# A change to a kernel

A Trainium2 kernel in raw Bass. Each change is traced through the code before it is run; then its result is given, and at the end why.

## The inputs

From the reference program:

~~~python
kernel_name = 'mk_adaln_d1_jaxref_r4_cf4cc1'
~~~

The reference program's inputs, by name, type and shape:

~~~text
L0_attn_x: float32 [4, 2048, 256]
L0_attn_Wq: float32 [256, 256]
L0_attn_Wk: float32 [256, 256]
L0_attn_Wv: float32 [256, 256]
L0_attn_Wo: float32 [256, 256]
L0_ffn_norm_gamma: float32 [256]
L0_ffn_slot_norm_gamma: float32 [256]
L0_ffn_slot_embeds: float32 [8, 128, 256]
L0_ffn_w1: float32 [8, 256, 1024]
L0_ffn_b1: float32 [8, 1024]
L0_ffn_w2: float32 [8, 1024, 256]
L0_ffn_b2: float32 [8, 256]
L0_c: float32 [4, 256]
L0_wmod: float32 [256, 1536]
~~~

## The kernel

This version passes the check below. Parts that the changes do not touch are left out, as marked.

~~~python
import concourse.bass as bass
from concourse import mybir
from contextlib import ExitStack
import numpy as np
B, T, D = 4, 2048, 256
H, HD = 16, 16
P = 128
NT = T // P
NC = 4
CH = T // NC
KD = D // P
E, S, HID = 8, 128, 1024
M = E * S
JH = HID // P
PARTS = 3
PROWS = PARTS * HD
# ... lines 17 to 19 left out
NMX = 3
# ... lines 21 to 25 left out
HG = 4
NG = H // HG
NK = NG * NC
# ... lines 29 to 31 left out
STEPS = [(k, j) for k in range(NK) for j in range(steps_of_chunk(k))]
NSTEP = len(STEPS)
FIRST_STEP = [STEPS.index((k, 0)) for k in range(NK)]
LAST_STEP = [FIRST_STEP[k] + steps_of_chunk(k) - 1 for k in range(NK)]
# ... lines 36 to 38 left out
UNITS = []
# ... lines 40 to 43 left out
SU = len(UNITS)
FIRST_UNIT = [[u[0] for u in UNITS].index(s) for s in range(NSTEP)]
LAST_UNIT = [FIRST_UNIT[s + 1] - 1 if s + 1 < NSTEP else SU - 1 for s in range(NSTEP)]
# ... lines 47 to 56 left out
MAXES = []
# ... lines 58 to 63 left out
MU = len(MAXES)
ROWS_AT = [next(m for m, x in enumerate(MAXES) if x[0] == k and x[2] == "rows") for k in range(NK)]
LAST_MAX = [max(m for m, x in enumerate(MAXES) if x[0] == k and x[2] != "rows") for k in range(NK)]
FIRST_MAX = [next(m for m, x in enumerate(MAXES) if x[0] == k) for k in range(NK)]
FIRST_WITH_MAXES = 7
EARLY = FIRST_MAX[2]
# ... lines 70 to 86 stand in the diff
def after_units(last, behind):
    out = {}
    for i, u in enumerate(last):
        out.setdefault(u + behind, []).append(i)
    return out
LAST_UNIT_OF_CHUNK = [LAST_UNIT[LAST_STEP[k]] for k in range(NK)]
WEIGH_AFTER = after_units(LAST_UNIT, WEIGH_BEHIND)
EVAC_AFTER = after_units(LAST_UNIT_OF_CHUNK, EVAC_BEHIND)
TURN_AFTER = after_units(LAST_UNIT_OF_CHUNK, TURN_BEHIND)
# ... lines 96 to 103 stand in the diff
    ALU, ACT, AX = mybir.AluOpType, mybir.ActivationFunctionType, mybir.AxisListType
    x1_park = nc.dram_tensor("x1_park", (B, P, NT * D), f32, kind="Internal").ap()
    q_park = nc.dram_tensor("q_parts", (PROWS, H, T), bf16, kind="Internal").ap()
    k_park = nc.dram_tensor("k_parts", (PROWS + PARTS, H, T), bf16, kind="Internal").ap()
    mod_park = nc.dram_tensor("modulation", (B, 4 * D), f32, kind="Internal").ap()
    nc.disable_value_cache = True
    ctx = ExitStack()
    with ctx:
        def sb(name, shape, dt=f32):
            return ctx.enter_context(nc.sbuf_tensor(name, shape, dt))
        def sem(name):
            return ctx.enter_context(nc.semaphore(name))
        snT = sb("snT", [P, KD, M])
        wqkT = sb("wqkT", [P, KD, 4, P])
        wvT = sb("wvT", [P, KD, D])
        woT = sb("woT", [P, KD, D])
# ... lines 120 to 122 left out
        ident = sb("ident", [P, P])
        identb = sb("identb", [P, P], bf16)
        maskTb = sb("maskTb", [P, HG, P], bf16)
# ... lines 126 to 128 left out
        gam16 = sb("gam16", [P, D])
        b1T = sb("b1T", [P, E * JH])
        siluT = sb("siluT", [P, KD, B])
# ... lines 132 to 152 left out
        R2 = sb("R2", [P, 16384])
        R3 = sb("R3", [P, 4104])
        R4 = sb("R4", [P, 4096])
        def view(r, a, n, dt=f32):
            v = r[:, a:a + n]
            return v if dt == f32 else v.bitcast(dt)
        kst = [view(R1, 8192 * i, 4096, bf16).rearrange("p (h t) -> p h t", h=HG) for i in range(2)]
        qst = [view(R1, 8192 * i + 4096, 4096, bf16).rearrange("p (h t) -> p h t", h=HG) for i in range(2)]
        Eb = [view(R2, 2048 * i, 2048).rearrange("p (h t) -> p h t", h=HG) for i in range(ESLOTS)]
        vall = view(R2, 8192, NT * H * VC).rearrange("p (t h c) -> p t h c", t=NT, h=H)
        outT = [view(R2, 12800 + 512 * i, 512) for i in range(2)]
        otok = view(R4, 0, 4096).rearrange("p (t d) -> p t d", d=D)
# ... lines 165 to 171 stand in the diff
        rope_rest = [v[:, 0:512].bitcast(bf16) for v in rope]
        rope_parts = [v[:, 1024:2048].bitcast(bf16).rearrange("p (x t) -> p x t", t=CH) for v in rope]
        OT = view(R3, 0, 4096).rearrange("p (k t) -> p k t", k=KD)
# ... lines 175 to 189 left out
        pw = view(R2, 0, 2048).rearrange("p (w r d) -> p w r d", w=4, r=2)
        pse = view(R2, 2048, 2048).rearrange("p (e d) -> p e d", e=E)
        wmod_sb = view(R2, 4096, 3072).rearrange("p (k n) -> p k n", k=KD)
        psg = view(R2, 7168, 256)
        pb1 = view(R2, 7424, 128)
# ... lines 195 to 201 stand in the diff
        gate_sign = view(R1, 13312, 512).rearrange("p (n d) -> p n d", d=D)
        gate_mag = view(R1, 13824, 512).rearrange("p (n d) -> p n d", d=D)
        ps = ctx.enter_context(nc.psum_tensor("ps", [P, 8, 512], f32))
        dumped = ps[:, 6:8, :].rearrange("p n t -> p (n t)")
# ... lines 206 to 212 stand in the diff
        s_zero = sem("zeros_made")
        s_pt = sem("prologue_pe_done")
        s_pe_ = sem("prologue_evacuated")
# ... lines 216 to 219 left out
        s_mrow = sem("modulation_rows_ready")
        s_mpark = sem("modulation_rows_parked")
        s_modl = sem("modulation_of_batch_loaded")
        s_id = sem("bf16_identity_and_masks_ready")
        s_pss = sem("slot_squares_summed")
        s_psd = sem("slot_norms_ready")
        s_sn = sem("slot_embeddings_scaled")
# ... lines 227 to 233 left out
        s_rab = sem("rope_products_ready")
        s_rr = sem("roped_ready")
# ... lines 236 to 242 stand in the diff
        s_vf = sem("v_evacuated")
        s_vone = sem("value_ones_preset")
        s_ld = [sem(f"group_loaded{i}") for i in range(2)]
        s_bias = [sem(f"max_rows_loaded{i}") for i in range(3)]
        s_mx = sem("max_block_in_psum")
        s_mxf = sem("max_block_reduced")
        s_nm = sem("negmax_parts_ready")
        s_st = sem("score_unit_in_psum")
# ... lines 251 to 293 left out
        s_out = sem("out_stored")
        s_dvb = sem("dve_own")
        s_own_nm = sem("negmax_step")
# ... lines 297 to 304 stand in the diff
            sp.dma_start(ident[:, :], ident_in).then_inc(s_w, 16)
            sp.dma_start(pc[0:B, :], cond).then_inc(s_w, 16)
            def load_x(b):
# ... lines 308 to 329 stand in the diff
                    for qk in range(2):
                        i = 2 * c + qk
# ... lines 332 to 348 stand in the diff
                def load_bias(k):
                    g, c = divmod(k, NC)
                    sp.wait_ge(s_mxf, b * MU + (ROWS_AT[k] + 1 + NMX))
                    for h in range(HG):
                        sp.dma_start(qst[g % 2][KROWS:BROWS, h, c * CH:(c + 1) * CH],
                                     nrow[4 * PARTS * h:4 * PARTS * (h + 1), k % 3, :]).then_inc(s_bias[k % 3], 16)
                for k in range(NK):
                    load_bias(k)
                    if k == 0:
# ... lines 358 to 370 stand in the diff
                    sp.wait_ge(s_x1, b * 8 + 2 * c + 2)
                    sp.dma_start(x1_park[b, :, 1024 * c:1024 * c + 1024],
# ... lines 373 to 380 left out
                sp.dma_start(b2b, b2.rearrange("(o e) d -> o e d", o=1).to_broadcast([P, E, D])).then_inc(s_b2, 16)
# ... lines 382 to 393 left out
            sp.wait_ge(s_out, B * 16 * NC)
            sp.wait_ge(s_park, B * 16 * NC)
        @block.tensor
        def _(pe):
            mm, tr = nc.tensor.matmul, nc.tensor.transpose
# ... lines 399 to 404 left out
            last.then_inc(s_pt, 1)
# ... lines 406 to 408 left out
            last.then_inc(s_pt, 1)
            pe.wait_ge(s_pe_, 2)
            pe.wait_ge(s_wm, 16)
            for q in range(4):
                for f in range(KD):
                    mm(ps[:, 4, P + q * B:P + q * B + B], wmod_sb[:, f, q * P:(q + 1) * P], siluT[:, f, :],
# ... lines 415 to 424 stand in the diff
                    if c:
                        pe.wait_ge(s_te, b * 24 + 2 * c + k - 1)
                    for r in range(4):
                        last = tr(ps[:, 6 + k, r * P:(r + 1) * P], xh[:, 4 * c + r, k * P:(k + 1) * P], ident[:, :])
                    last.then_inc(s_tp, 1)
            def project(b, i):
                c, qk = divmod(i, 2)
                if qk == 0:
                    pe.wait_ge(s_te, b * 24 + 2 * c + 2)
                if c:
# ... lines 435 to 440 stand in the diff
                                  hT[:, k, c * CH:(c + 1) * CH], start=k == 0, stop=k == 1)
                last.then_inc(s_qk, 1)
            def max_unit(b, m):
                k, h, kind, r, kc = MAXES[m]
                g, c = divmod(k, NC)
                bank = NST + m % NMX
                if m == FIRST_MAX[k]:
                    if g == 0:
# ... lines 449 to 457 stand in the diff
                def kt(i, n):
                    return kst[g % 2][0:KROWS, h, i * P:(i + n) * P]
                if kind == "rows":
                    pe.wait_ge(s_nm, b * NK + (k + 1))
                    last = tr(ps[0:PARTS * HG * 4, bank, 0:P // 2].bitcast(bf16),
# ... lines 463 to 477 left out
            def combine(b, n):
# ... lines 479 to 485 left out
                for e in range(E):
                    last = mm(ps[:, 6 + n % 2, 0:D + 1], EcT[:, e, n * P:(n + 1) * P], eo[:, e, :],
                              start=e == 0, stop=e == E - 1)
                last.then_inc(s_cm, 1)
            for c in range(NC):
# ... lines 491 to 509 stand in the diff
                def values(i):
                    if i >= 2:
                        pe.wait_ge(s_vf, b * 8 + i - 1)
                    elif i == 0:
# ... lines 514 to 520 stand in the diff
                            last = mm(ps[:, 6 + i % 2, r * D:(r + 1) * D], hT[:, k, t * P:(t + 1) * P], wvT[:, k, :],
                                      start=k == 0, stop=k == 1)
                    last.then_inc(s_v, 1)
                def score_unit(u):
# ... lines 525 to 529 left out
                    if u >= NST:
                        pe.wait_ge(s_ex, b * SU + (u + 1 - NST))
# ... lines 532 to 539 left out
                    last.then_inc(s_st, 1)
                def weigh(s):
# ... lines 542 to 544 left out
                    if j == 0:
                        if k:
                            pe.wait_ge(s_ev, b * NK + k)
                        else:
                            pe.wait_ge(s_vone, b + 1)
                    pe.wait_ge(s_ex, b * SU + (LAST_UNIT[s] + 1))
# ... lines 551 to 554 left out
                def output_transposes(k):
                    pe.wait_ge(s_ev, b * NK + (k + 1))
                    if k:
                        pe.wait_ge(s_on, b * NK + k)
# ... lines 559 to 561 left out
                m = EARLY
                for i in range(8):
                    values(i)
                    while m < values_by(i):
# ... lines 566 to 571 stand in the diff
                    while m < MAXES_BY[u]:
                        max_unit(b, m)
# ... lines 574 to 590 left out
                pe.wait_ge(s_on, (b + 1) * NK)
                pe.wait_ge(s_ex, (b + 1) * SU)
# ... lines 593 to 703 left out
                    for n in range(NT):
                        combine(b, n)
# ... lines 706 to 721 stand in the diff
            for w in range(2):
                for k in range(KD):
                    last = nc.scalar.copy(wqkT[:, k, 2 * w:2 * w + 2, :].rearrange("p r t -> p (r t)"),
                                          ps[:, w, k * 256:(k + 1) * 256])
            last.then_inc(s_pe_, 1)
            act.wait_ge(s_pt, 2)
            nc.scalar.copy(siluT[:, :, :].rearrange("p k b -> p (k b)"), ps[:, 4, 0:KD * B]).then_inc(s_pe_, 1)
# ... lines 729 to 731 left out
            def modulated(b, c):
                for k in range(KD):
                    act.wait_ge(s_tp, b * 24 + 2 * c + k + 1)
                    A(hT[:, k, c * CH:(c + 1) * CH], ps[:, 6 + k, :], ACT.Identity, bias=modcol[:, k, b:b + 1],
                      scale=modcol[:, 2 + k, b:b + 1]).then_inc(s_te, 1)
# ... lines 737 to 766 stand in the diff
                    nc.scalar.copy(vall[:, 2 * i:2 * i + 2, :, 0:HD],
                                   ps[:, 6 + i % 2, :].rearrange("p (t h d) -> p t h d", t=2, h=H)).then_inc(s_vf, 1)
                def evacuate(k):
                    act.wait_ge(s_pvq, b * NSTEP + (LAST_STEP[k] + 1))
# ... lines 771 to 782 stand in the diff
                for c in range(NC):
                    for k in range(KD):
                        act.wait_ge(s_tp, b * 24 + 8 + 2 * c + k + 1)
                        nc.scalar.copy(OT[:, k, c * CH:(c + 1) * CH], ps[:, k, :]).then_inc(s_te, 1)
# ... lines 787 to 798 left out
                def xnT_chunk(c):
                    act.wait_ge(s_pj, b * 8 + 2 * c + 2)
                    for k in range(KD):
                        act.wait_ge(s_tp, b * 24 + 16 + 2 * c + k + 1)
                        nc.scalar.copy(xnT[:, k, c * CH:(c + 1) * CH], ps[:, k, :]).then_inc(s_te, 1)
                def logits_tile(n):
                    act.wait_ge(s_L, b * 16 + n + 1)
                    buf = 4 + 2 * (n % 2)
                    nc.scalar.copy(L[:, n, :], ps[:, buf:buf + 2, :].rearrange("p n t -> p (n t)")).then_inc(s_Lc, 1)
# ... lines 808 to 820 left out
                def turned_logits(v):
                    act.wait_ge(s_lt, b * 32 + v + 1)
                    c, e = divmod(v, E)
                    nc.scalar.copy(EcT[:, e, c * CH:(c + 1) * CH], ps[:, 2 + v % 2, :]).then_inc(s_ltc, 1)
# ... lines 825 to 835 left out
                def broadcast(i):
                    act.wait_ge(s_bc, b * 8 + i + 1)
                    if i < 2:
                        dst = negMb[:, i * 512:(i + 1) * 512]
                    elif i < 6:
                        dst = negcb[:, (i - 2) * 512:(i - 1) * 512]
                    else:
                        dst = rdb[:, (i - 6) * 512:(i - 5) * 512]
# ... lines 844 to 886 left out
                def store(c):
                    act.wait_ge(s_o, b * 16 + 4 * c + 4)
                    act.dma_start(ob[:, 4 * c:4 * c + 4, :], x1[:, 4 * c:4 * c + 4, :]).then_inc(s_out, 16)
# ... lines 890 to 903 left out
        def _(pool):
            G = nc.gpsimd
            G.memset(pones[0:PARTS * H, :], 1.0).then_inc(s_one, 1)
            G.memset(zerosb[:, :], 0.0).then_inc(s_zero, 1)
# ... lines 908 to 926 stand in the diff
                    pool.wait_ge(s_cm, b * NT)
                G.memset(vall[:, :, :, HD:VC], 1.0).then_inc(s_vone, 1)
                for c in range(NC):
                    pool.wait_ge(s_h0, b * 4 + c + 1)
                    v = xn[:, 4 * c:4 * c + 4, :]
                    G.tensor_tensor(out=v, in0=v, in1=modb[:, 1:2, :].to_broadcast([P, 4, D]),
                                    op=ALU.add).then_inc(s_h1, 1)
                pool.wait_ge(s_be, b * 8 + 2)
                for n in range(2, NT, 3):
                    G.tensor_tensor(out=L[:, n, :], in0=L[:, n, :], in1=negMb, op=ALU.add).then_inc(s_edg, 1)
# ... lines 937 to 939 left out
        def _(dve):
            V = nc.vector
            n_own = [0]
            def link(ins):
                n_own[0] += 1
                ins.then_inc(s_dvb, 1)
                dve.wait_ge(s_dvb, n_own[0])
# ... lines 947 to 953 left out
            V.tensor_tensor(out=pc[0:B, :], in0=pc[0:B, :], in1=psq[0:B, :], op=ALU.mult).then_inc(s_silu, 1)
            def statistics(src, c, done):
# ... lines 956 to 962 left out
                last.then_inc(done, 1)
# ... lines 964 to 975 left out
            def products(b, i):
                c, qk = divmod(i, 2)
# ... lines 978 to 995 stand in the diff
                if kind == "rows":
                    if k >= 3:
                        dve.wait_ge(s_bias[k % 3], (b * BIAS_USES[k % 3] + k // 3) * 64)
                    dve.wait_ge(s_mx, b * MU + (m + 1))
                    V.tensor_copy(nrow[:, k % 3, :], ps[0:PARTS * HG * 4, bank, 0:P // 2].bitcast(bf16)).then_inc(s_mxf, 1)
                    return
                of = pm[:, k % 2, h]
                dve.wait_ge(s_mx, b * MU + (m + 1))
                mx = lambda o, i: V.tensor_reduce(o, i, AX.X, ALU.max)
                if kind == "diag":
                    last = mx(of[:, :, 0], ps[:, bank, :].rearrange("p (r t) -> p r t", t=P))
                elif kind == "odd":
                    mx(of[:, 1, 1:2], ps[:, bank, 0:P])
                    last = mx(of[:, 3, 1:2], ps[:, bank, P:4 * P])
                elif kind == "even":
                    last = mx(of[:, 2, 1:2], ps[:, bank, 0:2 * P])
                else:
                    last = mx(of[:, r, 2 + kc:3 + kc], ps[:, bank, :])
                last.then_inc(s_mxf, 1)
                if m in LAST_MAX:
                    negmax(b, k)
            def negmax(b, k):
                dve.wait_ge(s_mxf, b * MU + (LAST_MAX[k] + 1 + NMX))
                V.tensor_reduce(negm[:, :, :], pm[:, k % 2, :, :, 0:2 + k % NC], AX.X, ALU.max, negate=True).then_inc(s_own_nm, 1)
                at = 4 * (b * NK + k)
                dve.wait_ge(s_own_nm, at + 1)
                V.tensor_copy(negp[:, :, 0, :], negm[:, :, :]).then_inc(s_own_nm, 1)
                dve.wait_ge(s_own_nm, at + 2)
                V.tensor_tensor(out=negr[:, :, :], in0=negm[:, :, :], in1=negp[:, :, 0, :], op=ALU.subtract).then_inc(s_own_nm, 1)
                dve.wait_ge(s_own_nm, at + 3)
                V.tensor_copy(negp[:, :, 1, :], negr[:, :, :]).then_inc(s_own_nm, 1)
                dve.wait_ge(s_own_nm, at + 4)
                V.tensor_tensor(out=negp[:, :, 2, :], in0=negr[:, :, :], in1=negp[:, :, 1, :], op=ALU.subtract).then_inc(s_nm, 1)
            for c in range(NC):
                ln1_statistics(0, c)
            ln1_norm(0)
            dve.wait_ge(s_modp, 1)
# ... lines 1033 to 1041 stand in the diff
            link(V.tensor_scalar(mag, mag, 0.25, None, ALU.max))
            V.scalar_tensor_tensor(out=gates, in0=sign, scalar=-1.0, in1=mag, op0=ALU.add, op1=ALU.mult).then_inc(s_mrow, 1)
            dve.wait_ge(s_tab, 32)
            products(0, 0)
            products(0, 1)
            remainder(0, 0)
# ... lines 1048 to 1058 stand in the diff
            link(V.tensor_scalar(rnorm[:, 0:E], rnorm[:, 0:E], float(D) ** 0.5, None, ALU.mult))
            for e in range(E):
# ... lines 1061 to 1075 stand in the diff
                    dve.wait_ge(s_own_rd, b * NK + (k + 1))
                    V.tensor_tensor(out=otok[:, 4 * c:4 * c + 4, HG * HD * g:HG * HD * (g + 1)].rearrange("p t (h d) -> p t h d", h=HG),
                                    in0=src[:, :, :, 0:HD], in1=rden[:, :, :].unsqueeze(3).to_broadcast([P, 4, HG, HD]),
                                    op=ALU.mult).then_inc(s_on, 1)
# ... lines 1080 to 1083 left out
                for u in range(SU):
# ... lines 1085 to 1087 left out
                    for k in GATHER_AFTER.get(u, ()):
                        gather(k)
                        if k == NC:
                            dve.wait_ge(s_modl, (b + 1) * 16)
                            V.tensor_tensor(out=wogT[:, :, :], in0=woT[:, :, :], in1=modb[:, 0:1, :].to_broadcast([P, KD, D]),
                                            op=ALU.mult).then_inc(s_wog, 1)
                gather(NK - 1)
                dve.wait_ge(s_xr, b * 16 + 16)
                def ln2(c):
                    for i in (2 * c, 2 * c + 1):
                        dve.wait_ge(s_pj, b * 8 + i + 1)
                        v = xres[:, 2 * i:2 * i + 2, :].rearrange("p t d -> p (t d)")
                        V.tensor_tensor(out=v, in0=ps[:, 2 + i % 2, :], in1=v, op=ALU.add).then_inc(s_x1, 1)
# ... lines 1101 to 1109 left out
                    V.tensor_tensor(out=v, in0=v, in1=modb[:, 2:3, :].to_broadcast([P, 4, D]),
                                    op=ALU.mult).then_inc(s_h0, 1)
# ... lines 1112 to 1126 left out
                def slot_max(v):
                    c, e = divmod(v, E)
                    dve.wait_ge(s_ltc, b * 32 + v + 1)
                    V.tensor_reduce(maxM[:, e, c:c + 1], EcT[:, e, c * CH:(c + 1) * CH], AX.X, ALU.max).then_inc(s_lmx, 1)
# ... lines 1131 to 1138 left out
                def build_diag(col, i):
                    if i:
                        dve.wait_ge(s_bc, b * 8 + i)
                    V.tensor_tensor(out=diag[:, :, :], in0=ident[:, :].unsqueeze(1).to_broadcast([P, 4, P]),
                                    in1=col.unsqueeze(2).to_broadcast([P, 4, P]), op=ALU.mult).then_inc(s_dg, 1)
# ... lines 1144 to 1149 left out
                for n in range(NT):
                    if n % 3 != 2:
                        V.tensor_tensor(out=L[:, n, :], in0=L[:, n, :], in1=negMb, op=ALU.add).then_inc(s_eds, 1)
                    if 1 <= n <= 4:
                        build_diag(negc[:, 4 * n - 4:4 * n], n + 1)
                    if n >= 8:
# ... lines 1156 to 1159 left out
                        V.tensor_tensor(out=EcT[:, e, :], in0=EcT[:, e, :], in1=negcb, op=ALU.add).then_inc(s_lsub, 1)
# ... lines 1161 to 1166 left out
                for k in range(KD):
                    for mh in range(2):
                        V.tensor_tensor(out=slotsT[:, k, mh * 512:(mh + 1) * 512], in0=ps[:, 2 * k + mh, :],
                                        in1=rdb[:, mh * 512:(mh + 1) * 512], op=ALU.mult).then_inc(s_sT, 1)
                dve.wait_ge(s_sT, b * 4 + 4)
                link(V.memset(eo[:, :, D:D + 1], 1.0))
                def expert_bias(e):
                    dve.wait_ge(s_y, b * 8 + e + 1)
                    V.tensor_tensor(out=eo[:, e, 0:D], in0=ps[:, 4 + e % 2, 0:D], in1=b2b[:, e, :], op=ALU.add).then_inc(s_eo, 1)
# ... lines 1176 to 1185 left out
                def out_tile(n):
# ... lines 1187 to 1193 left out
                    V.tensor_tensor(out=x1[:, n, :], in0=x1[:, n, :], in1=tmp[n % 2], op=ALU.add).then_inc(s_o, 1)
                if b + 1 < B:
# ... lines 1196 to 1198 left out
                    for i in range(2, QU):
                        out_tile(i - 2)
                        remainder(b + 1, i - 1)
                        products(b + 1, i)
# ... lines 1203 to 1209 stand in the diff
                            m += 1
                else:
# ... lines 1212 to 1216 left out
def _constants():
# ... lines 1218 to 1222 left out
    return {"rope_cos": np.cos(ang).astype(np.float32), "rope_sin": np.sin(ang).astype(np.float32),
            "ident": np.eye(P, dtype=np.float32), "mask": np.tile(tri, (1, 4)), "maskT": np.ascontiguousarray(tri.T)}
def kernel(**inputs):
# ... lines 1226 to 1233 left out
    for name, a in given.items():
        arrays[f"in_{name}_dram"] = a
        args.append(nc.dram_tensor(f"in_{name}_dram", a.shape, _mybir.dt.from_np(a.dtype), kind="ExternalInput").ap())
    args.append(nc.dram_tensor("out_0_dram", (B, T, D), _mybir.dt.float32, kind="ExternalOutput").ap())
# ... lines 1238 to 1240 left out
~~~

## The check

Each version is built for the chip and then run in the instruction-level simulator with its race detector on. The run must end, and the outputs must be finite and agree with the reference within bounds. A version can fail by a data race, a semaphore race, a deadlock, NaN or inf, wrong values, a read of memory that it has not written, or a refusal by the build. The simulator fills memory that was never written with NaN and refuses most reads of bytes that still belong to an earlier tile.

## Change 1, to the kernel above

~~~diff
--- before.py
+++ after.py
@@ -70,17 +70,14 @@
 def early_by(n):
     return EARLY * (n + 1 - FIRST_WITH_MAXES) // (NT - FIRST_WITH_MAXES)
 def values_by(i):
-    return EARLY + 2 * (i + 1)
+    return EARLY + 2 * (i + 1) + i // 2
 def max_pace():
-    pace, ahead, behind, t, done, out = 1.15, 84, 6.5, float(values_by(7)), 0.0, []
-    for u, (s, _, n, w) in enumerate(UNITS):
-        k = STEPS[s][0]
-        if u == FIRST_UNIT[FIRST_STEP[k]]:
-            t = max(t, ROWS_AT[k] + behind)
-        out.append(min(MU, int(t)))
-        weight = 0.2 + 0.8 * n * w / CH
-        done += weight
-        t = max(t, min(t + pace * weight, done + ahead))
+    lead, behind = values_by(7), 8
+    end = FIRST_UNIT[FIRST_STEP[NK - 1]] - behind
+    least = {FIRST_UNIT[FIRST_STEP[k]]: min(MU, ROWS_AT[k] + behind) for k in range(NK)}
+    out = []
+    for u in range(SU):
+        out.append(max(out[-1] if out else 0, min(MU, lead + (MU - lead) * u // end), least.get(u, 0)))
     return out
 MAXES_BY = max_pace()
 WEIGH_BEHIND, EVAC_BEHIND, TURN_BEHIND, GATHER_BEHIND = 3, 5, 8, 9
@@ -96,8 +93,13 @@
 GATHER_AFTER = after_units(LAST_UNIT_OF_CHUNK, GATHER_BEHIND)
 ESLOTS = 4
 QU = 2 * NC
-RSETS = 3
-SET_USES = [len(range(i, QU, RSETS)) for i in range(RSETS)]
+RSETS = 5
+SETS_OF_BATCH = [5, 3, 3, 3]
+def set_of(b, i):
+    return i % SETS_OF_BATCH[b]
+def set_parked(b, i):
+    before = [(d, j) for d in range(b + 1) for j in range(QU) if d < b or j <= i]
+    return 32 * sum(set_of(d, j) == set_of(b, i) for d, j in before)
 def adaln_block(nc, x, Wq, Wk, Wv, Wo, norm_gamma, slot_gamma, slot_embeds, w1, b1, w2, b2, cond, wmod,
                 rope_cos, rope_sin, ident_in, mask_in, maskT_in, out):
     f32, bf16 = mybir.dt.float32, mybir.dt.bfloat16
@@ -165,7 +167,7 @@
         xres = view(R1, 4096, 4096).rearrange("p (t d) -> p t d", d=D)
         xh = view(R4, 0, 4096).rearrange("p (t d) -> p t d", d=D)
         hT = view(R1, 8192, 4096).rearrange("p (k t) -> p k t", k=KD)
-        rope = [view(R4, 0, 2048), view(R4, 2048, 2048), view(R3, 0, 2048)]
+        rope = [view(R4, 0, 2048), view(R4, 2048, 2048), view(R3, 0, 2048), view(R2, 14336, 2048), view(R2, 4096, 2048)]
         rope_prod = [v.rearrange("p (n t) -> p n t", t=CH) for v in rope]
         rope_out = [v[:, 0:1024] for v in rope]
         rope_part = [[v[:, 1024 + 512 * j:1536 + 512 * j].bitcast(bf16) for j in range(2)] for v in rope]
@@ -195,7 +197,7 @@
         pc = view(R2, 7552, 256)
         pmaskT = view(R2, 7808, 128)
         psq = view(R2, 7936, 256)
-        psquares = view(R2, 14336, 2048).rearrange("p (e d) -> p e d", e=E)
+        psquares = view(R2, 6144, 1024, bf16).rearrange("p (e d) -> p e d", e=E)
         pmask = view(R3, 2048, 512)
         pones = view(R3, 2560, 1024, bf16)
         mrow = view(R1, 12288, 1024).rearrange("p (n d) -> p n d", d=D)
@@ -206,7 +208,8 @@
         s_w = sem("identity_and_condition_loaded")
         s_wqk = sem("qk_weights_loaded")
         s_wm = sem("modulation_weights_loaded")
-        s_w2 = sem("other_weights_loaded")
+        s_w2 = sem("value_weights_and_masks_loaded")
+        s_w3 = sem("slot_embeddings_loaded")
         s_tab = sem("rope_tables_loaded")
         s_one = sem("ones_made")
         s_ones = sem("ones_parked")
@@ -236,7 +239,7 @@
         s_p0 = sem("first_part_ready")
         s_r2 = sem("first_rest_ready")
         s_p1 = sem("second_part_ready")
-        s_p2 = sem("third_part_ready")
+        s_p2 = [sem(f"third_part_ready_{n}") for n in "qk"]
         s_pk = [sem(f"parts_parked{i}") for i in range(RSETS)]
         s_ldf = [sem(f"first_group_loaded{c}") for c in range(NC)]
         s_v = sem("v_in_psum")
@@ -297,8 +300,12 @@
         s_own_rd = sem("output_sum_inverted")
         BIAS_USES = [6, 5, 5]
         LOAD_USES = [1, 2]
-        def set_parked(b, i):
-            return 32 * (b * SET_USES[i % RSETS] + i // RSETS + 1)
+        def load_group(eng, g, tokens, loaded):
+            heads = slice(HG * g, HG * g + HG)
+            for a, n, at in ((0, 48, 0), (48, 16, 0), (64, 32, 0)):
+                eng.dma_start(qst[g % 2][a:a + n, :, tokens], q_park[at:at + n, heads, tokens]).then_inc(loaded, 16)
+            for a, n, at in ((0, 48, 0), (48, 32, 16), (80, 16, 32), (96, 3, 48)):
+                eng.dma_start(kst[g % 2][a:a + n, :, tokens], k_park[at:at + n, heads, tokens]).then_inc(loaded, 16)
         block = ctx.enter_context(nc.Block())
         @block.sync
         def _(sp):
@@ -308,22 +315,23 @@
                 xi = x[b].rearrange("(t p) d -> p t d", p=P)
                 for c in range(NC):
                     sp.dma_start(xh[:, 4 * c:4 * c + 4, :], xi[:, 4 * c:4 * c + 4, :]).then_inc(s_x[c], 16)
-            load_x(0)
             for w, src in enumerate((Wq, Wk)):
                 v = src.rearrange("(h f i) d -> f i h d", f=2, i=HD // 2)
                 for f in range(2):
                     sp.dma_start(pw[:, w, f, :], v[f]).then_inc(s_wqk, 16)
-            sp.dma_start(wmod_sb, wmod.rearrange("(k p) n -> p k n", p=P)).then_inc(s_wm, 16)
+            load_x(0)
+            for w, src in ((2, Wv), (3, Wo)):
+                sp.dma_start(pw[:, w, :, :], src.rearrange("(r p) d -> p r d", p=P)).then_inc(s_w2, 16)
+            sp.dma_start(pmask, mask_in).then_inc(s_w2, 16)
+            sp.dma_start(pmaskT, maskT_in).then_inc(s_w2, 16)
+            sp.dma_start(pb1[0:E * JH, :], b1.rearrange("e (j p) -> (e j) p", p=P)).then_inc(s_w2, 16)
+            sp.dma_start(pse, slot_embeds.rearrange("e s d -> s e d")).then_inc(s_w3, 16)
+            sp.dma_start(psg, slot_gamma.rearrange("(o d) -> o d", o=1).to_broadcast([P, D])).then_inc(s_w3, 16)
+            sp.dma_start(gam16[:, :], norm_gamma.rearrange("(o d) -> o d", o=1).to_broadcast([P, D])).then_inc(s_w3, 16)
             sp.wait_ge(s_one, 1)
             sp.dma_start(k_park[PROWS:PROWS + PARTS, :, :].rearrange("r h t -> (r h) t"), pones[0:PARTS * H, :]).then_inc(s_ones, 16)
             sp.wait_ge(s_mrow, 1)
             sp.dma_start(mod_park, mrow[0:B, :, :].rearrange("p n d -> p (n d)")).then_inc(s_mpark, 16)
-            def load_group(g, tokens, loaded):
-                heads = slice(HG * g, HG * g + HG)
-                for a, n, at in ((0, 48, 0), (48, 16, 0), (64, 32, 0)):
-                    sp.dma_start(qst[g % 2][a:a + n, :, tokens], q_park[at:at + n, heads, tokens]).then_inc(loaded, 16)
-                for a, n, at in ((0, 48, 0), (48, 32, 16), (80, 19, 32)):
-                    sp.dma_start(kst[g % 2][a:a + n, :, tokens], k_park[at:at + n, heads, tokens]).then_inc(loaded, 16)
             def qkv_transfers(b):
                 for c in range(NC):
                     tokens = slice(c * CH, (c + 1) * CH)
@@ -332,17 +340,17 @@
                         park = (q_park, k_park)[qk][0:PROWS].rearrange("(x i) h t -> (i h) x t", i=HD // 2)
                         first, third = ((0, 4), (2, 0))[qk]
                         sp.wait_ge(s_p1, b * QU + i + 1)
-                        sp.dma_start(park[:, first:first + 4, tokens], rope_parts[i % RSETS]).then_inc(s_pk[i % RSETS], 16)
-                        sp.wait_ge(s_p2, b * QU + i + 1)
+                        sp.dma_start(park[:, first:first + 4, tokens], rope_parts[set_of(b, i)]).then_inc(s_pk[set_of(b, i)], 16)
+                        sp.wait_ge(s_p2[qk], b * NC + c + 1)
                         sp.dma_start(park[:, third:third + 2, tokens],
-                                     rope_rest[i % RSETS].rearrange("p (x t) -> p x t", t=CH)).then_inc(s_pk[i % RSETS], 16)
+                                     rope_rest[set_of(b, i)].rearrange("p (x t) -> p x t", t=CH)).then_inc(s_pk[set_of(b, i)], 16)
                     if c == 0:
                         sp.wait_ge(s_ones, 16)
                         if b:
                             sp.wait_ge(s_y, b * E)
                     for i in (2 * c, 2 * c + 1):
-                        sp.wait_ge(s_pk[i % RSETS], set_parked(b, i))
-                    load_group(0, tokens, s_ldf[c])
+                        sp.wait_ge(s_pk[set_of(b, i)], set_parked(b, i))
+                    load_group(sp, 0, tokens, s_ldf[c])
             qkv_transfers(0)
             sp.wait_ge(s_mpark, 16)
             for b in range(B):
@@ -358,13 +366,6 @@
                         sp.wait_ge(s_o, b * NT) if b else None
                         sp.dma_start(modb[:, :, :].rearrange("p n d -> p (n d)"), mod_park[b:b + 1, :].to_broadcast([P, 4 * D])
                                      ).then_inc(s_modl, 16)
-                        sp.wait_ge(s_v, (b + 1) * 8)
-                        sp.wait_ge(s_out, b * 16 * NC) if b else None
-                        load_group(1, slice(0, T), s_ld[1])
-                    elif k % NC == 1 and NC < k < 3 * NC:
-                        g = k // NC + 1
-                        sp.wait_ge(s_st, b * SU + (LAST_UNIT_OF_CHUNK[NC * (g - 1) - 1] + 1))
-                        load_group(g, slice(0, T), s_ld[g % 2])
                 sp.wait_ge(s_st, b * SU + (LAST_UNIT_OF_CHUNK[3 * NC - 1] + 1))
                 sp.dma_start(xres, x[b].rearrange("(t p) d -> p t d", p=P)).then_inc(s_xr, 16)
                 for c in range(NC):
@@ -415,10 +416,9 @@
                        start=f == 0, stop=f == 1)
             for n in range(2):
                 for f in range(KD):
-                    last = mm(ps[0:B, 5 + n, :], siluT[:, f, :], wmod_sb[:, f, (n + 1) * 512:(n + 2) * 512],
+                    last = mm(ps[0:B, 2 + n, :], siluT[:, f, :], wmod_sb[:, f, (n + 1) * 512:(n + 2) * 512],
                               start=f == 0, stop=f == 1)
             last.then_inc(s_modp, 1)
-            pe.wait_ge(s_mrow, 1)
             def turn_xhat(b, c):
                 pe.wait_ge(s_xh, b * NC + c + 1)
                 for k in range(KD):
@@ -435,6 +435,8 @@
                     pe.wait_ge(s_rab, b * QU + i - 1)
                 elif b and qk:
                     pe.wait_ge(s_eo, b * E)
+                elif b == 0 and qk == 0:
+                    pe.wait_ge(s_mrow, 1)
                 for f in range(2):
                     for k in range(KD):
                         last = mm(ps[:, 2 + 2 * qk + f, :], wqkT[:, k, 2 * qk + f, :],
@@ -449,9 +451,9 @@
                         if c == 0:
                             pe.wait_ge(s_rab, (b + 1) * QU)
                             pe.wait_ge(s_id, 1)
-                        pe.wait_ge(s_ldf[c], (b + 1) * 96)
+                        pe.wait_ge(s_ldf[c], (b + 1) * 112)
                     elif c == 0:
-                        pe.wait_ge(s_ld[g % 2], (b * LOAD_USES[g % 2] + (g + 1) // 2) * 96)
+                        pe.wait_ge(s_ld[g % 2], (b * LOAD_USES[g % 2] + (g + 1) // 2) * 112)
                 pe.wait_ge(s_mxf, b * MU + (m + 1))
                 def qt(i):
                     return qst[g % 2][0:KROWS, h, i * P:(i + 1) * P]
@@ -491,19 +493,13 @@
                 turn_xhat(0, c)
             for i in range(QU):
                 project(0, i)
-            pe.wait_ge(s_w2, 128)
+            pe.wait_ge(s_w2, 80)
             for w in (2, 3):
                 for k in range(KD):
                     for r in range(2):
                         tr(ps[:, w - 2, (2 * k + r) * P:(2 * k + r + 1) * P], pw[:, w, r, k * P:(k + 1) * P], ident[:, :])
             pe.wait_ge(s_te, 8)
             tr(ps[:, 7, 0:E * JH], pb1[0:E * JH, :], ident[0:E * JH, 0:E * JH]).then_inc(s_pt, 1)
-            pe.wait_ge(s_pe_, 3)
-            pe.wait_ge(s_sn, 1)
-            for k in range(KD):
-                for e in range(E):
-                    last = tr(ps[:, 6 * k + e // 4, (e % 4) * P:(e % 4 + 1) * P], pse[:, e, k * P:(k + 1) * P], ident[:, :])
-            last.then_inc(s_pt, 1)
             for m in range(EARLY):
                 max_unit(0, m)
             for b in range(B):
@@ -514,7 +510,7 @@
                         if b:
                             pe.wait_ge(s_o, b * NT)
                         else:
-                            pe.wait_ge(s_pe_, 4)
+                            pe.wait_ge(s_pe_, 3)
                     for r in range(2):
                         t = 2 * i + r
                         for k in range(KD):
@@ -566,6 +562,16 @@
                         max_unit(b, m)
                         m += 1
                 pe.wait_ge(s_vf, b * 8 + 8)
+                if b == 0:
+                    pe.wait_ge(s_sn, 1)
+                    for k in range(KD):
+                        for e in range(E):
+                            if k and e % 4 == 0:
+                                pe.wait_ge(s_pe_, 4 + e // 4)
+                            last = tr(ps[:, 6 + e // 4, (e % 4) * P:(e % 4 + 1) * P], pse[:, e, k * P:(k + 1) * P], ident[:, :])
+                            if e % 4 == 3:
+                                last.then_inc(s_pt, 1)
+                    pe.wait_ge(s_pe_, 7)
                 pe.wait_ge(s_zero, 1)
                 mm(ps[:, 6, :], zerosb[:, :], maskb[:, :, :].rearrange("p r t -> p (r t)"), start=True, stop=True)
                 for u in range(SU):
@@ -706,16 +712,9 @@
         @block.scalar
         def _(act):
             A = nc.scalar.activation
+            act.dma_start(wmod_sb, wmod.rearrange("(k p) n -> p k n", p=P)).then_inc(s_wm, 16)
             for j, src in enumerate((rope_cos, rope_sin)):
                 act.dma_start(table[:, j, :], src.rearrange("(h i) t -> i h t", i=HD // 2)).then_inc(s_tab, 16)
-            for w, src in ((2, Wv), (3, Wo)):
-                act.dma_start(pw[:, w, :, :], src.rearrange("(r p) d -> p r d", p=P)).then_inc(s_w2, 16)
-            act.dma_start(pse, slot_embeds.rearrange("e s d -> s e d")).then_inc(s_w2, 16)
-            act.dma_start(psg, slot_gamma.rearrange("(o d) -> o d", o=1).to_broadcast([P, D])).then_inc(s_w2, 16)
-            act.dma_start(gam16[:, :], norm_gamma.rearrange("(o d) -> o d", o=1).to_broadcast([P, D])).then_inc(s_w2, 16)
-            act.dma_start(pb1[0:E * JH, :], b1.rearrange("e (j p) -> (e j) p", p=P)).then_inc(s_w2, 16)
-            act.dma_start(pmask, mask_in).then_inc(s_w2, 16)
-            act.dma_start(pmaskT, maskT_in).then_inc(s_w2, 16)
             act.wait_ge(s_w, 32)
             A(psq[0:B, :], pc[0:B, :], ACT.Exp, scale=-1.0).then_inc(s_silu_e, 1)
             act.wait_ge(s_pt, 1)
@@ -737,30 +736,26 @@
             def parts(b, i):
                 qk = i % 2
                 act.wait_ge(s_rr, b * QU + i + 1)
-                nc.scalar.copy(rope_part[i % RSETS][qk], rope_out[i % RSETS]).then_inc(s_p0, 1)
+                nc.scalar.copy(rope_part[set_of(b, i)][qk], rope_out[set_of(b, i)]).then_inc(s_p0, 1)
                 act.wait_ge(s_r2, b * QU + i + 1)
-                nc.scalar.copy(rope_part[i % RSETS][1 - qk], rope_out[i % RSETS]).then_inc(s_p1, 1)
+                nc.scalar.copy(rope_part[set_of(b, i)][1 - qk], rope_out[set_of(b, i)]).then_inc(s_p1, 1)
             ln1_deviation(0)
             act.wait_ge(s_mod, 1)
             for c in range(NC):
                 modulated(0, c)
             for i in range(QU):
                 parts(0, i)
-            act.wait_ge(s_w2, 128)
+            act.wait_ge(s_pt, 3)
+            for w, dst in ((0, wvT), (1, woT)):
+                for k in range(KD):
+                    nc.scalar.copy(dst[:, k, :], ps[:, w, k * 256:(k + 1) * 256])
+            nc.scalar.copy(b1T[:, :], ps[:, 7, 0:E * JH]).then_inc(s_pe_, 1)
+            act.wait_ge(s_w3, 48)
             for e in range(E):
                 last = A(psquares[:, e, :], pse[:, e, :], ACT.Square, accum_out=ssq[:, e:e + 1])
             last.then_inc(s_pss, 1)
             act.wait_ge(s_pss, 1)
             A(ssq[:, 0:E], ssq[:, 0:E], ACT.Sqrt).then_inc(s_psd, 1)
-            act.wait_ge(s_pt, 3)
-            for w, dst in ((0, wvT), (1, woT)):
-                for k in range(KD):
-                    nc.scalar.copy(dst[:, k, :], ps[:, w, k * 256:(k + 1) * 256])
-            nc.scalar.copy(b1T[:, :], ps[:, 7, 0:E * JH]).then_inc(s_pe_, 1)
-            act.wait_ge(s_pt, 4)
-            for k in range(KD):
-                last = nc.scalar.copy(snT[:, k, :], ps[:, 6 * k:6 * k + 2, :].rearrange("p n t -> p (n t)"))
-            last.then_inc(s_pe_, 1)
             for b in range(B):
                 for i in range(8):
                     act.wait_ge(s_v, b * 8 + i + 1)
@@ -771,12 +766,22 @@
                     if k >= 2:
                         act.wait_ge(s_ot, b * NK + (k - 1))
                     nc.scalar.copy(outT[k % 2], ps[:, 6, :]).then_inc(s_ev, 1)
+                if b == 0:
+                    for k in range(KD):
+                        for n in range(2):
+                            act.wait_ge(s_pt, 4 + 2 * k + n)
+                            nc.scalar.copy(snT[:, k, n * 512:(n + 1) * 512], ps[:, 6 + n, :]).then_inc(s_pe_, 1)
+                act.wait_ge(s_out, b * 16 * NC) if b else None
+                load_group(act, 1, slice(0, T), s_ld[1])
                 for u, (s, h0, n, w) in enumerate(UNITS):
                     if u == FIRST_UNIT[s] and s >= ESLOTS:
                         act.wait_ge(s_pvq, b * NSTEP + (s + 1 - ESLOTS))
                     act.wait_ge(s_st, b * SU + (u + 1))
                     A(Eb[s % ESLOTS][:, h0:h0 + n, 0:w], ps[:, u % NST, 0:n * w].rearrange("p (n w) -> p n w", n=n),
                       ACT.Exp, scale=SCALE).then_inc(s_ex, 1)
+                    for g in range(2, NG):
+                        if u == LAST_UNIT_OF_CHUNK[NC * (g - 1) - 1]:
+                            load_group(act, g, slice(0, T), s_ld[g % 2])
                     for k in EVAC_AFTER.get(u, ()):
                         evacuate(k)
                 evacuate(NK - 1)
@@ -908,19 +913,20 @@
             G.memset(ones[:, :], 1.0).then_inc(s_zero, 1)
             def third_part(b, i):
                 pool.wait_ge(s_p1, b * QU + i + 1)
-                G.tensor_tensor(out=rope_rest[i % RSETS], in0=rope_out[i % RSETS], in1=rope_part[i % RSETS][1 - i % 2],
-                                op=ALU.subtract).then_inc(s_p2, 1)
+                G.tensor_tensor(out=rope_rest[set_of(b, i)], in0=rope_out[set_of(b, i)], in1=rope_part[set_of(b, i)][1 - i % 2],
+                                op=ALU.subtract).then_inc(s_p2[i % 2], 1)
             def rotate(b, i):
                 pool.wait_ge(s_rab, b * QU + i + 1)
-                v = rope_prod[i % RSETS]
+                v = rope_prod[set_of(b, i)]
                 G.tensor_tensor(out=v[:, 0, :], in0=v[:, 0, :], in1=v[:, 3, :], op=ALU.subtract)
                 G.tensor_tensor(out=v[:, 1, :], in0=v[:, 1, :], in1=v[:, 2, :], op=ALU.add).then_inc(s_rr, 1)
             def rope_units(b):
                 for i in range(QU):
                     rotate(b, i)
-                    if i:
+                    if i and (b or i % 2):
                         third_part(b, i - 1)
-                third_part(b, QU - 1)
+                if b:
+                    third_part(b, QU - 1)
             rope_units(0)
             for b in range(B):
                 if b:
@@ -978,18 +984,23 @@
                 dve.wait_ge(s_qk, b * QU + i + 1)
                 if i == 1:
                     dve.wait_ge(s_tp, b * 24 + 8)
-                elif i >= RSETS:
-                    dve.wait_ge(s_pk[i % RSETS], set_parked(b, i - RSETS))
+                elif i >= SETS_OF_BATCH[b]:
+                    dve.wait_ge(s_pk[set_of(b, i)], set_parked(b, i - SETS_OF_BATCH[b]))
                 cs = table[:, :, c * CH:(c + 1) * CH]
-                v = rope_prod[i % RSETS]
+                v = rope_prod[set_of(b, i)]
                 for f in range(2):
                     last = V.tensor_tensor(out=v[:, 2 * f:2 * f + 2, :],
                                            in0=ps[:, 2 + 2 * qk + f, :].unsqueeze(1).to_broadcast([P, 2, CH]), in1=cs, op=ALU.mult)
                 last.then_inc(s_rab, 1)
             def remainder(b, i):
                 dve.wait_ge(s_p0, b * QU + i + 1)
-                V.tensor_tensor(out=rope_out[i % RSETS], in0=rope_out[i % RSETS], in1=rope_part[i % RSETS][i % 2],
+                V.tensor_tensor(out=rope_out[set_of(b, i)], in0=rope_out[set_of(b, i)], in1=rope_part[set_of(b, i)][i % 2],
                                 op=ALU.subtract).then_inc(s_r2, 1)
+            def third_of_k(c):
+                i = 2 * c + 1
+                dve.wait_ge(s_p1, i + 1)
+                V.tensor_tensor(out=rope_rest[set_of(0, i)], in0=rope_out[set_of(0, i)], in1=rope_part[set_of(0, i)][0],
+                                op=ALU.subtract).then_inc(s_p2[1], 1)
             def reduce_unit(b, m):
                 k, h, kind, r, kc = MAXES[m]
                 bank = NST + m % NMX
@@ -1033,9 +1044,9 @@
             V.tensor_copy(modcol[:, 0:2, :].rearrange("p q b -> p (q b)"), ps[:, 4, P:P + 2 * B])
             V.tensor_scalar(modcol[:, 2:4, :].rearrange("p q b -> p (q b)"), ps[:, 4, P + 2 * B:P + 4 * B], 1.0, None, ALU.add
                             ).then_inc(s_mod, 1)
-            V.tensor_copy(mrow[0:B, 0:2, :].rearrange("p n d -> p (n d)"), ps[0:B, 5, :])
-            V.tensor_scalar(mrow[0:B, 2, :], ps[0:B, 6, 0:D], 1.0, None, ALU.add)
-            link(V.tensor_copy(mrow[0:B, 3, :], ps[0:B, 6, D:2 * D]))
+            V.tensor_copy(mrow[0:B, 0:2, :].rearrange("p n d -> p (n d)"), ps[0:B, 2, :])
+            V.tensor_scalar(mrow[0:B, 2, :], ps[0:B, 3, 0:D], 1.0, None, ALU.add)
+            link(V.tensor_copy(mrow[0:B, 3, :], ps[0:B, 3, D:2 * D]))
             gates, sign, mag = mrow[0:B, 0:4:3, :], gate_sign[0:B, :, :], gate_mag[0:B, :, :]
             link(V.tensor_scalar(sign, gates, 0.0, 2.0, ALU.is_ge, ALU.mult))
             link(V.scalar_tensor_tensor(out=mag, in0=gates, scalar=-1.0, in1=gates, op0=ALU.mult, op1=ALU.max))
@@ -1048,11 +1059,18 @@
             for i in range(2, QU):
                 products(0, i)
                 remainder(0, i - 1)
+                if i % 2:
+                    third_of_k(i // 2 - 1)
             remainder(0, QU - 1)
-            dve.wait_ge(s_w2, 128)
+            third_of_k(NC - 1)
+            dve.wait_ge(s_w2, 80)
             V.tensor_copy(maskb[:, :, :].rearrange("p r t -> p (r t)"), pmask)
-            V.tensor_copy(maskTb[:, :, :], pmaskT.unsqueeze(1).to_broadcast([P, HG, P]))
-            V.tensor_scalar(gam16[:, :], gam16[:, :], float(D) ** 0.5, None, ALU.mult).then_inc(s_id, 1)
+            V.tensor_copy(maskTb[:, :, :], pmaskT.unsqueeze(1).to_broadcast([P, HG, P])).then_inc(s_id, 1)
+            V.sem_inc(s_mxf, NMX)
+            for m in range(EARLY):
+                reduce_unit(0, m)
+            dve.wait_ge(s_w3, 48)
+            V.tensor_scalar(gam16[:, :], gam16[:, :], float(D) ** 0.5, None, ALU.mult)
             dve.wait_ge(s_psd, 1)
             link(V.tensor_scalar(rnorm[:, 0:E], ssq[:, 0:E], 1e-12, None, ALU.max))
             link(V.reciprocal(rnorm[:, 0:E], rnorm[:, 0:E]))
@@ -1061,15 +1079,12 @@
                 last = V.scalar_tensor_tensor(out=pse[:, e, :], in0=pse[:, e, :], scalar=rnorm[:, e:e + 1], in1=psg,
                                               op0=ALU.mult, op1=ALU.mult)
             last.then_inc(s_sn, 1)
-            V.sem_inc(s_mxf, NMX)
-            for m in range(EARLY):
-                reduce_unit(0, m)
             for b in range(B):
                 def gather(k):
                     g, c = divmod(k, NC)
                     if k == 0:
-                        for i in range(RSETS):
-                            dve.wait_ge(s_pk[i], 32 * (b + 1) * SET_USES[i])
+                        for i in range(QU - SETS_OF_BATCH[b], QU):
+                            dve.wait_ge(s_pk[set_of(b, i)], set_parked(b, i))
                     dve.wait_ge(s_ot, b * NK + (k + 1))
                     src = ps[:, 7, :].rearrange("p (t h i) -> p t h i", t=4, h=HG)
                     V.reciprocal(rden[:, :, :], src[:, :, :, HD]).then_inc(s_own_rd, 1)
@@ -1203,7 +1218,7 @@
                     m = 0
                     for n in range(QU - 2, NT):
                         out_tile(n)
-                        if n == QU - 2:
+                        if n == QU - 1:
                             remainder(b + 1, QU - 1)
                         while m < early_by(n):
                             reduce_unit(b + 1, m)
~~~

### Trace

1. Hunks in order.
 - Pacing: `values_by` gains `i // 2`; `max_pace` is rewritten.
 - `RSETS` 3→5, with `set_of` and `set_parked`; rope sets 3 and 4 at R2 14336 and R2 4096; `psquares` moves to R2 6144.
 - Semaphores: `s_w3` is new, `s_p2` becomes a pair, `s_pk` becomes five.
 - `load_group` takes an engine and issues 7 DMAs. Groups 1 to 3 move from SP to ACT.
 - SP/ACT prologue loads are redistributed.
 - Modulation matmuls go from banks 5,6 to 2,3; the `s_mrow` wait moves into `project`.
 - The slot transposes move behind the values, in banks 6,7, with `s_pt` 4..7 and `s_pe_` 4..7.
 - K third parts of batch 0 move from Pool to DVE. DVE runs the early maxes before the slot scaling. One `remainder` moves from n=6 to n=7.

2. Rope sets. Batch 0 gives units 0..7 the sets 0,1,2,3,4,0,1,2. `products(0,5)` waits for set 0 at 32, `products(0,6)` for set 1 at 32, `products(0,7)` for set 2 at 32. In batch 1 `products(1,3)` waits for set 0 at 64+32=96. The gather of batch 0 waits for units 3..7, which covers all five sets, before batch 1 rewrites any. Counts agree.

3. Does set 4 (R2 4096..6144) hit `wmod_sb` (4096..7168)? `products(0,4)` follows DVE's `s_modp` wait, so the matmuls have read it. It also shares bytes with `Eb[2]`. PE runs FIRST_MAX[2] within `values` and waits `s_ldf[2]`; SP issues that load after `set_parked(0,4)`. Score units come after it. `psquares` takes 6144..7168, 2048 bf16 per partition, and is written after `s_pt` 3. Both placements hold.

4. Third parts. Pool does i-1 for i=1,3,5,7: units 0,2,4,6. DVE does `third_of_k(0)` at i=3, (1) at i=5, (2) at i=7, (3) after the loop: units 1,3,5,7. `rope_part[...][0]` is what ACT's second copy writes for odd i, signalled by `s_p1`. Each semaphore gets 4 a batch, matching `b * NC + c + 1`. `products(0,6)` needs unit 1 parked, whose third part DVE made at i=3: no cycle. Batch 1's Pool increments of `s_p2[1]` depend on DVE products issued after all four DVE ones, so no mixed increments.

5. Prologue PSUM. Banks 2,3 are read by DVE before `s_mrow`; `project(0,0)`, the first writer of bank 2, now waits `s_mrow`. `turn_xhat` uses banks 6,7, no longer used by the modulation. The bank 4 read precedes `s_mrow` on DVE, and `project(0,1)` comes after the same wait. Closed.

6. Load counts: `s_w2` gets Wv, Wo, mask, maskT, b1 = 5·16 = 80. `s_w3` gets 3·16 = 48. `load_group` has 3+4 DMAs = 112, and K rows 48+32+16+3 = 99 as before. All waits match.

7. Slot transposes. `s_pe_` is 3 after the `b1T` copy. PE raises `s_pt` to 4 and 5 for k=0, then waits `s_pe_` 4 before reusing bank 6 and 5 before bank 7. ACT's copies raise it to 7, awaited before the zero matmul. PE waits `s_vf` 8 beforehand. DVE's early reductions need only PE and `s_ldf[0..1]`, so `s_sn` arrives.

8. Pacing. In `reduce_unit` each head of chunk c has diag, odd, even and 4c full blocks, except that c=0 has no full ones; with one rows unit that gives 13, 29, 45, 61 a group. MU is then 592 and EARLY 41. FIRST_MAX[8] = 295 is reached near 0.44 of `end`, after chunk 3's last unit, about a quarter of the way. ACT's load of group 2 can be issued before PE waits for it. At n=7 the remainder still precedes the reductions.

9. The moved `load_group(1)`. Removed from SP: the position after `qkv_transfers(b)` and `sp.wait_ge(s_mpark, 16)`, the wait `s_v >= (b+1)*8`, and the `s_out` wait. On ACT the last two remain: the loop over `s_v, b * 8 + i + 1` ends at 8(b+1), and `s_out` is explicit. hT (shared with `kst[1]`) is thus finished.

10. Which line orders ACT's DRAM reads behind the parks? `load_group(act, 1, slice(0, T), s_ld[1])` reads heads 4..7 of `q_park` and `k_park` for all 2048 tokens. Tokens 1536..2047 are written by SP's DMAs for units 6 and 7, whose completion is `s_pk[1]` and `s_pk[2]` at 64 in batch 0. SP waits for them before the group 0 load of c=3, signalling `s_ldf[3]`. ACT has no `s_pk` wait. ACT's own `parts(0,7)` only precedes those DMAs.

11. An indirect route? PE's `s_v` increment in `values(i)` comes before its maxes up to `values_by(i)`. `values_by(7)` = 41+16+3 = 60, while FIRST_MAX[3] = 41+45 = 86. So PE has waited `s_ldf[0..2]`, never `s_ldf[3]`, before the eighth `s_v` or the slot transposes. `s_sn` comes from DVE, whose `s_pk` waits so far cover units 0..2 in batch 0; the full ones sit in `gather(0)`, later. `s_w3` and `s_pt` add nothing. Batches 1 to 3 have the same gap. The printed ACT code between the last `s_vf` copy and the load is contiguous, so no hidden wait sits there.

12. Could queue order serve? The parks are on SP's queue, the load on ACT's. The Trainium skill's DMA page says a DMA that reads what another wrote needs the first one's completion semaphore, and nothing orders DMAs across engines. The read-after-write stays open.

13. A second gap: `qst[1]` starts at R1 12288, the bytes of `mrow`. SP's DMA to `mod_park` reads `mrow[0:B]` and signals `s_mpark`; SP waits it after `qkv_transfers(0)`, and nothing PE, DVE or Pool waits on before ACT's load comes after that SP wait. The write into partitions 0..3 is unordered with that read. Groups 2 and 3 are ordered by then: ACT has waited `s_st` of units that needed all of group 0.

14. Weighing: sets, counts, banks and pacing hold. Two unordered pairs come from moving group 1 to ACT; the first is the DRAM read of chunk 3's parts, present in every batch. No deadlock was found. Timing may usually give right values, but the race detector should report the missing order, so a data race is the forecast.

Verdict before the run: it fails with a data race (chance of passing: 14 in 100).

### Result

The version failed with a data race.

~~~text
RaceCondition: Single-core race (core 0)
READ(q_parts) without proper synchronization with prior op WRITE(q_parts) that updates parts_parked1 to 48, but this READ only waited on parts_parked1 >= 32. Both are SDMA packets (numbered per (queue, engine) ring, over the whole run, in the order their producers registered them): prior is packets on HWDGE queue of SP (qSPDynamicHW) engines 0,1,2,3,4,5,6,7,8,9,10,11,12,13,14,15 (#53 on engine 0); current is packets on HWDGE queue of Activation (qActDynamicHW) engines 0,1,2,3,4,5,6,7,8,9,10,11,12,13,14,15 (#3 on engine 0): different DMA queues, and nothing but a waited semaphore orders packets [cut]
Prior Instruction I-127 :  SP DMACopy wait:S[second_part_ready]>=7 out=[dt.bfloat16@q_parts_set+1536:[[2048, 128], [262144, 4], [1, 512]]] in=[dt.bfloat16@R4_set+6144:[[8192, 128], [512, 4], [1, 512]]] queue=qSPDynamicHW mode=Copy oob_is_err=True cce_op=AluOpType.bypass single_packet=False ant_dge_precooked=True  update:S[parts_parked1]+=16
Current Instruction I-20332 : ACT DMACopy out=[dt.bfloat16@R1_set+24576:[[32768, 48], [1, 8192]]] in=[dt.bfloat16@q_parts_set+8192:[[32768, 48], [1, 8192]]] queue=qActDynamicHW mode=Copy oob_is_err=True cce_op=AluOpType.bypass single_packet=False ant_dge_precooked=True  update:S[group_loaded1]+=16
~~~

## Trying a fix

Step 10 found this fault. The prior write is unit 6's first park, q_parts +1536, taking parts_parked1 from 32 to 48; the current read is ACT's load from head 4. A repair needs final s_pk waits on ACT, and s_mpark for the gap of step 13. The message is cut after "packets".

~~~diff
--- before.py
+++ after.py
@@ -773,4 +773,7 @@
                             nc.scalar.copy(snT[:, k, n * 512:(n + 1) * 512], ps[:, 6 + n, :]).then_inc(s_pe_, 1)
                 act.wait_ge(s_out, b * 16 * NC) if b else None
+                for i in range(QU - SETS_OF_BATCH[b], QU):
+                    act.wait_ge(s_pk[set_of(b, i)], set_parked(b, i))
+                act.wait_ge(s_mpark, 16)
                 load_group(act, 1, slice(0, T), s_ld[1])
                 for u, (s, h0, n, w) in enumerate(UNITS):
~~~

Units 3..7 of batch 0, and 5..7 later, hold the last use of every set in play, so their full counts cover all parks that group 1 reads; `s_mpark` closes the `mrow` overwrite. ACT has by then issued its own parts of batch 0, so no cycle shows there. For later batches that rests on left-out lines. The main risk is another fault of this large change that the first one hid. Chance of passing: 85 in 100.

The patched version passed the check.

The pass confirms that the patch orders the q_parts read. It cures the fault: the `s_pk` waits cover all of the batch's parks. The try was wrong to say that `s_mpark` is needed for a gap of step 13 and closes the `mrow` overwrite: that pair was ordered without it, as the hindsight shows, and this wait was not tested alone. ACT gives up issuing a batch's group 1 load while those parks finish. Another place would be SP, after `qkv_transfers(b)`, with its old waits, which takes back that move. The patched version was not run on a chip.

## Why change 1 failed

The rule comes from the message and from the DMA page of the Trainium skill: between DMAs on SP's and ACT's queues, only a waited completion semaphore orders one DMA's read behind another's write.

In the passing kernel SP issued `load_group(1, ...)` itself, after its own waits `sp.wait_ge(s_pk[i % RSETS], set_parked(b, i))` for every unit.

A chip could be harmed: nothing orders the two queues, so stale parts may be read (not run).

The trace in hindsight. The forecast was right, and steps 10 to 12 decided it: `ACT has no s_pk wait`, no indirect route, different queues.

Steps 8 and 11 take 41, 86, 295 and 592 from the order of `MAXES`, whose lines are left out.

Step 13 is false where it calls the write of `qst[1]` over `mrow` unordered with the read by SP's `mod_park` DMA, and so is step 14 where it counts two unordered pairs. SP issues the `mod_park` DMA before the parks, on the same queue, and unit 0's parks run on all 16 engines. Within one ring a later packet's write comes after an earlier packet's read, so once unit 0's parks are complete the read of `mrow` is over. SP waits for those parks before the load that signals `s_ldf[0]`, PE waits for `s_ldf[0]` before its first max and so before the values, and ACT waits for `s_v`. No run shows that pair by itself, since the patched version waits for `s_mpark` together with the parks. The gap claimed for batches 1 to 3 was not run alone either.

To carry over. When a DMA load moves to another issuing engine, look through every completion semaphore the old engine had waited on earlier in its stream, not only the waits beside the moved line. For each DMA among them whose written bytes the load reads, find its completion wait on the new engine or along a chain to it.
